# A change to a kernel

A Trainium2 kernel in Tile for eight cores. Each change is traced through the code before it is run; then its result is given, and at the end why.

## The inputs

From the reference program:

~~~python
kernel_name = 'mk_prb_d2_jaxref_r8_741ee9'
~~~

The reference program's inputs, by name, type and shape, before any split over the cores:

~~~text
L0_attn_x: bfloat16 [4, 1024, 128]
L0_attn_wq: bfloat16 [128, 128]
L0_attn_bq: bfloat16 [128]
L0_attn_wk: bfloat16 [128, 128]
L0_attn_bk: bfloat16 [128]
L0_attn_wv: bfloat16 [128, 128]
L0_attn_bv: bfloat16 [128]
L0_attn_wo: bfloat16 [128, 128]
L0_attn_bo: bfloat16 [128]
L0_ffn_router_w: bfloat16 [7, 128]
L0_ffn_routing_bias: bfloat16 [7]
L0_ffn_sw1: bfloat16 [352, 128]
L0_ffn_sw2: bfloat16 [128, 352]
L0_ffn_sw3: bfloat16 [352, 128]
L0_ffn_ew1: bfloat16 [7, 352, 128]
L0_ffn_ew2: bfloat16 [7, 128, 352]
L0_ffn_ew3: bfloat16 [7, 352, 128]
L1_attn_w_in: bfloat16 [384, 128]
L1_attn_b_in: bfloat16 [384]
L1_attn_w_out: bfloat16 [128, 128]
L1_attn_b_out: bfloat16 [128]
L1_ffn_theta: bfloat16 [128, 128]
L1_ffn_phi: bfloat16 [128, 128]
L1_ffn_theta_noise: bfloat16 [128, 128]
L1_ffn_phi_noise: bfloat16 [128, 128]
~~~

## The kernel

This version passes the check below.

~~~python
import math
import concourse.bass as bass
import concourse.tile as tile
from concourse import mybir
DT = mybir.dt
BF = DT.bfloat16
F32 = DT.float32
F32R = DT.float32r
F16 = DT.float16
OP = mybir.AluOpType
AF = mybir.ActivationFunctionType
AX = mybir.AxisListType
ET = mybir.EngineType
EPS = 1e-5
NH, HD, SL = 16, 8, 32
NE, IN = 8, 352
def input_shard_spec():
    return {"L0_attn_x": (("core_a", "core_b"), None, None)}
def kernel(tc, ins, outs):
    nc = tc.nc
    out = outs[0]
    V, S, G, T = nc.vector, nc.scalar, nc.gpsimd, nc.tensor
    with (
        tc.sbuf_pool(name="cst", bufs=1) as cp,
        tc.sbuf_pool(name="wk", bufs=2) as wk,
        tc.sbuf_pool(name="dpool", bufs=6) as dp,
        tc.psum_pool(name="ps_s", bufs=2) as pss,
        tc.psum_pool(name="ps_m", bufs=3) as psm,
        tc.psum_pool(name="ps_a", bufs=1) as psa,
        tc.manual_schedule(engines={ET.Activation}),
    ):
        _body(tc, nc, ins, out, V, S, G, T, cp, wk, dp, pss, psm, psa)
def _body(tc, nc, ins, out, V, S, G, T, cp, wk, dp, pss, psm, psa):
    def mm_tile(shape, dtype=F32):
        return psm.tile(shape, dtype, name="mm", tag="mm")
    x3 = ins["L0_attn_x"]
    xall = cp.tile([128, 8, 128], BF, name="xall")
    for i, eng in enumerate((nc.sync, nc.scalar)):
        eng.dma_start(out=xall[:, 4 * i:4 * i + 4, :], in_=x3[0, 512 * i:512 * i + 512, :].rearrange("(p c) d -> p c d", p=128))
    ident = cp.tile([128, 128], BF, name="ident")
    V.memset(ident[:], 1.0)
    G.affine_select(out=ident[:], in_=ident[:], compare_op=OP.is_equal, fill=0.0, base=0,
                    pattern=[[-1, 128]], channel_multiplier=1)
    vhalf = nc.vector.partition_id() % 2
    identf = cp.tile([128, 128], F32, name="identf")
    def load(name, shape, ap, eng, dtype=BF):
        t = cp.tile(shape, dtype, name=name)
        eng.dma_start(out=t[:], in_=ap)
        return t
    brow = cp.tile([1, 4, 128], BF, name="brow")
    wqk = cp.tile([128, 2, 128], BF, name="wqk")
    nc.scalar.dma_start(out=wqk[:, 0, :], in_=ins["L0_attn_wq"][:, :])
    nc.scalar.dma_start(out=wqk[:, 1, :], in_=ins["L0_attn_wk"][:, :])
    bias_in = lambda i, n, e: e.dma_start(out=brow[:, i, :], in_=ins["L0_attn_" + n][:].unsqueeze(0))
    bias_in(0, "bq", nc.scalar)
    bias_in(1, "bk", nc.scalar)
    S.preload_act_table(AF.Sqrt)
    early = dp.tile([128, 4096], F32R, name="early", tag="d")
    sq_q, sq_k = early[:, 0:512], early[:, 512:1536]
    selq, selk = (early[:, c:c + 512].rearrange("p (h s) -> p h s", s=SL) for c in (1536, 2048))
    w1n = early[:, 2560:3968].bitcast(BF).rearrange("p (b c) -> p b c", c=128)
    w32n = dp.tile([128, 2, 2816], BF, name="w32n", tag="d")
    w3n = w32n[:, 0].rearrange("p (b c) -> p b c", c=128)
    w2n = w32n[:, 1].rearrange("p (e i) -> p e i", i=IN)
    def load_rows(dst, shared, experts):
        e = experts.rearrange("e i c -> (e i) c")
        nc.sync.dma_start(out=dst[:, 0:19, :], in_=e[0:2432, :].rearrange("(b p) c -> p b c", p=128))
        nc.sync.dma_start(out=dst[0:32, 19, :], in_=e[2432:2464, :])
        nc.sync.dma_start(out=dst[32:128, 19, :], in_=shared[0:96, :])
        nc.sync.dma_start(out=dst[:, 20:22, :], in_=shared[96:352, :].rearrange("(b p) c -> p b c", p=128))
    load_rows(w1n, ins["L0_ffn_sw1"], ins["L0_ffn_ew1"])
    half = nc.sync.partition_id() % 2
    xown = cp.tile([128, 4, 128], BF, name="xown")
    nc.sync.dma_start(out=xown[:], in_=x3[0, bass.ds(half * 512, 512), :].rearrange("(p c) d -> p c d", p=128))
    ang = cp.tile([128, 4, 128], BF, name="ang")
    for i, n in enumerate(("theta", "phi", "theta_noise", "phi_noise")):
        nc.sync.dma_start(out=ang[:, i, :], in_=ins["L1_ffn_" + n][:, :])
    wv = load("wv", [128, 128], ins["L0_attn_wv"][:, :], nc.sync)
    bvc = load("bvc", [128, 1], ins["L0_attn_bv"][:].unsqueeze(1), nc.sync)
    bias_in(3, "bo", nc.sync)
    load_rows(w3n, ins["L0_ffn_sw3"], ins["L0_ffn_ew3"])
    nc.sync.dma_start(out=w2n[:, 0:7, :], in_=ins["L0_ffn_ew2"].rearrange("e c i -> c e i"))
    nc.sync.dma_start(out=w2n[:, 7, :], in_=ins["L0_ffn_sw2"][:, :])
    rw = load("rw", [7, 128], ins["L0_ffn_router_w"][:, :], nc.sync)
    rb = load("rb", [1, 7], ins["L0_ffn_routing_bias"][:].unsqueeze(0), nc.sync)
    wo = load("wo", [128, 128], ins["L0_attn_wo"][:, :], nc.sync)
    wv1 = cp.tile([128, 128], BF, name="wv1")
    bv1 = cp.tile([128, 1], BF, name="bv1")
    win = ins["L1_attn_w_in"].rearrange("(h r) c -> h r c", r=24)
    bin_ = ins["L1_attn_b_in"].rearrange("(h r) -> h r", r=24)
    for h in range(NH):
        nc.sync.dma_start(out=wv1[h * 8:h * 8 + 8, :], in_=win[h, 16:24, :])
        nc.sync.dma_start(out=bv1[h * 8:h * 8 + 8, :], in_=bin_[h, 16:24].unsqueeze(1))
    wout = load("wout", [128, 128], ins["L1_attn_w_out"][:, :], nc.sync)
    bout = load("bout", [1, 128], ins["L1_attn_b_out"][:].unsqueeze(0), nc.sync)
    eps_t = cp.tile([128, 1], F32, name="eps_t")
    V.memset(eps_t[:], EPS)
    wqs = cp.tile([128, NH, SL], BF, name="wqs")
    wks = cp.tile([128, NH, SL], BF, name="wks")
    bqs = cp.tile([1, NH, SL], BF, name="bqs")
    bks = cp.tile([1, NH, SL], BF, name="bks")
    zero = lambda t, e: e.memset(t.bitcast(DT.uint32), 0)
    zero(wqs[:], G)
    zero(wks[:], G)
    zero(bqs[:], G)
    zero(bks[:], G)
    G.memset(bqs[:, :, 9:10], 1.0)
    G.memset(bks[:, :, 8:9], 1.0)
    hind = cp.tile([128, NH], F32, name="hind")
    G.memset(hind[:], 1.0)
    G.affine_select(out=hind[:], in_=hind[:], compare_op=OP.is_ge, fill=0.0, base=0, pattern=[[-8, NH]],
                    channel_multiplier=1)
    G.affine_select(out=hind[:], in_=hind[:], compare_op=OP.is_ge, fill=0.0, base=7, pattern=[[8, NH]],
                    channel_multiplier=-1)
    G.memset(early[:, 1536:2560].bitcast(DT.uint32), 0)
    G.tensor_copy(out=selq[:, :, 8], in_=hind[:])
    G.tensor_copy(out=selk[:, :, 9], in_=hind[:])
    ones_r = cp.tile([1, 128], BF, name="ones_r")
    V.memset(ones_r[:], 1.0)
    G.tensor_copy(out=identf[:], in_=ident[:])
    ones_c = cp.tile([128, 128], BF, name="ones_c")
    G.memset(ones_c[:], 1.0)
    prio = cp.tile([128, 4, 7], F32, name="prio")
    for e in range(7):
        G.memset(prio[:, :, e:e + 1], float(8 - e))
    v_sb = cp.tile([128, 8, 168], BF, name="v_sb")
    vsl = v_sb[:, :, 0:144].rearrange("p c (h s) -> p c h s", s=9)
    G.memset(v_sb[:, :, 144:168], 0.0)
    G.memset(vsl[:, :, :, 8:9], 1.0)
    wt = mm_tile([128, 2, NH, HD], BF)
    T.transpose(wt[:, 0], wqk[:, 0, :], ident[:])
    T.transpose(wt[:, 1], wqk[:, 1, :], ident[:])
    wqkT = cp.tile([128, 2, 128], BF, name="wqkT")
    V.tensor_copy(out=wqkT[:].rearrange("p j (h d) -> p j h d", d=8), in_=wt[:])
    V.tensor_scalar(out=wqs[:, :, 0:8], in0=wt[:, 0], scalar1=-2.0, scalar2=None, op0=OP.mult)
    V.tensor_copy(out=wks[:, :, 0:8], in_=wt[:, 1])
    b8 = lambda i: brow[:, i, :].rearrange("o (h d) -> o h d", d=8)
    G.tensor_scalar(out=bqs[:, :, 0:8], in0=b8(0), scalar1=-2.0, scalar2=0.0, op0=OP.mult, op1=OP.add)
    G.tensor_copy(out=bks[:, :, 0:8], in_=b8(1))
    bcol_ps = mm_tile([128, 2, 5])
    for j, b in enumerate((bqs, bks)):
        for g in range(4):
            T.matmul(bcol_ps[:, j, g:g + 1], lhsT=b[:, 4 * g:4 * g + 4, :].rearrange("p h s -> p (h s)"),
                     rhs=ones_r[:, 0:1], start=True, stop=True)
        T.matmul(bcol_ps[:, j, 4:5], lhsT=brow[:, j, :], rhs=ones_r[:, 0:1], start=True, stop=True)
    bcol = cp.tile([128, 2, 5], F32, name="bcol")
    V.tensor_copy(out=bcol[:], in_=bcol_ps[:])
    def layernorm(x, n, tag, mv, rs):
        st = cp.tile([128, n, 6], F32, name="st" + tag)
        for c in range(n):
            V.bn_stats(out=st[:, c, :], in_=x[:, c, :])
        for c in range(n):
            V.bn_aggr(out=mv[:, c, :], in_=st[:, c, :])
        sd = cp.tile([128, n], F32, name="sd" + tag)
        S.activation(out=sd[:], in_=mv[:, :, 1], func=AF.Sqrt, bias=eps_t[:])
        V.reciprocal(rs, sd[:])
    def normalize(x, n, xn, mv, rs):
        for c in range(n):
            V.tensor_scalar(out=xn[:, c, :], in0=x[:, c, :], scalar1=mv[:, c, 0:1], scalar2=rs[:, c:c + 1],
                            op0=OP.subtract, op1=OP.mult)
    xn = cp.tile([128, 8, 128], BF, name="xn")
    xnT = cp.tile([128, 1024], BF, name="xnT")
    mv0 = cp.tile([128, 8, 2], F32, name="mv0")
    rs0 = cp.tile([128, 8], F32, name="rs0")
    for i in range(2):
        layernorm(xall[:, 4 * i:4 * i + 4, :], 4, "0%d" % i, mv0[:, 4 * i:4 * i + 4, :], rs0[:, 4 * i:4 * i + 4])
    for i in range(2):
        normalize(xall[:, 4 * i:4 * i + 4, :], 4, xn[:, 4 * i:4 * i + 4, :], mv0[:, 4 * i:4 * i + 4, :],
                  rs0[:, 4 * i:4 * i + 4])
        xt_ps = mm_tile([128, 4, 128], BF)
        for c in range(4):
            T.transpose(xt_ps[:, c, :], xn[:, 4 * i + c, :], ident[:])
        S.activation(out=xnT[:, 512 * i:512 * i + 512].rearrange("p (c t) -> p c t", c=4), in_=xt_ps[:], func=AF.Copy)
    xoT = cp.tile([128, 512], BF, name="xoT")
    V.tensor_copy(out=xoT[:], in_=xnT[:, bass.ds(vhalf * 512, 512)])
    q_sb = cp.tile([128, 4, 512], F32R, name="q_sb")
    k_sb = cp.tile([128, 4, 1024], F32R, name="k_sb")
    def xcols(j, c0):
        return xoT[:] if j == 0 else xnT[:, c0:c0 + 512]
    def square(dst, j, c0):
        ps = mm_tile([128, 512])
        T.matmul(ps[:], lhsT=wqkT[:, j, :], rhs=xcols(j, c0), start=True, stop=True)
        S.activation(out=dst, in_=ps[:], func=AF.Square, bias=bcol[:, j, 4:5])
    def project(dst, j, g, c0, sq):
        ps = mm_tile([128, 512])
        gs = lambda t: t[:, 4 * g:4 * g + 4, :].rearrange("p h s -> p (h s)")
        T.matmul(ps[:], lhsT=gs((wqs, wks)[j]), rhs=xcols(j, c0), start=True, stop=False)
        T.matmul(ps[:], lhsT=gs((selq, selk)[j]), rhs=sq, start=False, stop=True)
        V.tensor_scalar(out=dst, in0=ps[:], scalar1=bcol[:, j, g:g + 1], scalar2=None, op0=OP.add)
    def project_part(g, i):
        if i == 0:
            project(q_sb[:, g, :], 0, g, 0, sq_q)
        else:
            c0 = 512 * i - 512
            project(k_sb[:, g, c0:c0 + 512], 1, g, c0, sq_k[:, c0:c0 + 512])
    dts = {}
    def scores(a, g):
        d = dp.tile([128, 4, 8, 256], F16, name="d", tag="d")
        dts[a, g] = d
        for kp in range(4):
            for hp in range(2):
                ps = pss.tile([128, 2, 2, 256], F32, name="s", tag="s")
                for k2 in range(2):
                    for hh in range(2):
                        h = 2 * hp + hh
                        k0 = (2 * kp + k2) * 128
                        T.matmul(ps[:, hh, k2, :], lhsT=k_sb[32 * h:32 * h + 10, g, k0:k0 + 128],
                                 rhs=q_sb[32 * h:32 * h + 10, g, 256 * a:256 * a + 256], start=True, stop=True)
                V.tensor_scalar(out=d[:, 2 * hp:2 * hp + 2, 2 * kp:2 * kp + 2, :], in0=ps[:], scalar1=1e-12,
                                scalar2=None, op0=OP.max)
    def kview(t, k0, n):
        return t[:, :, k0:k0 + n, :]
    def sqrt_(a, g, k0=0, n=8):
        d = kview(dts[a, g], k0, n)
        S.activation(out=d, in_=d, func=AF.Sqrt)
    def exp_(a, g, k0=0, n=8):
        d = kview(dts[a, g], k0, n)
        S.activation(out=d.bitcast(BF), in_=d, func=AF.Exp, scale=-1.0)
    o_nat = [cp.tile([128, 2, 4, 32], BF, name="o_nat%d" % a) for a in range(2)]
    def attend(a, g):
        nn = psa.tile([128, 2, 256], F32, name="at", tag="at")
        num = nn[:, 0, :]
        nt = nn[:, 1, :].rearrange("p (c h s) -> p c h s", c=2, h=4)
        p = dts[a, g]
        for kc in range(8):
            for h in range(4):
                T.matmul(num[32 * h:32 * h + 32, :], lhsT=v_sb[:, kc, (4 * g + h) * 9:(4 * g + h) * 9 + 32], rhs=p[:, h, kc, :].bitcast(BF),
                         start=kc == 0, stop=kc == 7)
        ns = wk.tile([128, 256], F32, name="ns", tag="ns")
        V.tensor_copy(out=ns[:], in_=num)
        for c in range(2):
            T.transpose(nt[:, c].rearrange("p h s -> p (h s)"), ns[:, c * 128:c * 128 + 128], identf[:])
        r = wk.tile([128, 2, 4, 1], F32, name="r", tag="r")
        V.reciprocal(r[:], nt[:, :, :, 8:9])
        V.tensor_tensor(out=o_nat[a][:, :, g, :].rearrange("p c (h d) -> p c h d", d=8), in0=nt[:, :, :, 0:8],
                        in1=r[:].to_broadcast([128, 2, 4, 8]), op=OP.mult)
    a1 = wk.tile([128, 2, 128], F32, name="a1", tag="u")
    a2 = wk.tile([128, 2, 128], F32, name="a2", tag="u")
    a3 = wk.tile([128, 2, 128], F32, name="a3", tag="xg")
    MAGIC = 12582912.0
    G.tensor_tensor(out=a1[:], in0=ang[:, 0:2, :], in1=ang[:, 2:4, :], op=OP.add)
    G.tensor_scalar(out=a2[:], in0=a1[:], scalar1=1.0 / (2 * math.pi), scalar2=MAGIC, op0=OP.mult, op1=OP.add)
    G.tensor_scalar(out=a2[:], in0=a2[:], scalar1=-MAGIC, scalar2=0.0, op0=OP.add, op1=OP.add)
    G.tensor_scalar(out=a3[:], in0=a2[:], scalar1=-6.28125, scalar2=0.0, op0=OP.mult, op1=OP.add)
    G.tensor_tensor(out=a1[:], in0=a1[:], in1=a3[:], op=OP.add)
    G.tensor_scalar(out=a3[:], in0=a2[:], scalar1=-(2 * math.pi - 6.28125), scalar2=0.0, op0=OP.mult, op1=OP.add)
    G.tensor_tensor(out=a1[:], in0=a1[:], in1=a3[:], op=OP.add)
    G.tensor_scalar(out=a3[:], in0=a1[:], scalar1=3.1415925, scalar2=-3.1415925, op0=OP.min, op1=OP.max)
    w13T = cp.tile([128, 2, 22, 128], BF, name="w13T")
    fl = lambda j: w13T[:, j].rearrange("p b c -> p (b c)")
    def transpose_rows(j, src, ev):
        for b0 in range(0, 22, 8):
            n = min(8, 22 - b0)
            ps = mm_tile([128, 8, 128], BF)
            for b in range(n):
                T.transpose(ps[:, b, :], src[:, b0 + b, :], ident[:])
            ev(w13T[:, j, b0:b0 + n, :], ps[:, 0:n, :])
    transpose_rows(0, w1n, lambda o, i: V.tensor_copy(out=o, in_=i))
    square(sq_k[:, 0:512], 1, 0)
    square(sq_k[:, 512:1024], 1, 512)
    square(sq_q, 0, 0)
    for i in (1, 2, 0):
        project_part(0, i)
    for i in range(3):
        project_part(1, i)
    scores(0, 0)
    S.preload_act_table(AF.Silu)
    sl = cp.tile([128, 24, 512], BF, name="sl")
    for e in range(8):
        for ic in range(3):
            n = 128 if ic < 2 else 96
            r0 = e * IN + ic * 128
            h = mm_tile([128, 512])
            T.matmul(h[0:n, :], lhsT=fl(0)[:, r0:r0 + n], rhs=xoT[:], start=True, stop=True)
            S.activation(out=sl[0:n, 3 * e + ic, :], in_=h[0:n, :], func=AF.Silu)
    w1L = cp.tile([128, 3, 128], BF, name="w1L")
    sh = cp.tile([128, 128], F32, name="sh")
    S.activation(out=sh[:], in_=a3[:, 0, :], func=AF.Sin, scale=0.5)
    S.activation(out=w1L[:, 1, :], in_=a3[:, 1, :], func=AF.Sin)
    wvT = cp.tile([128, 128], BF, name="wvT")
    wv_ps = mm_tile([128, 128], BF)
    T.transpose(wv_ps[:], wv[:], ident[:])
    S.activation(out=wvT[:], in_=wv_ps[:], func=AF.Copy)
    for b in range(2):
        ps = mm_tile([128, 4, 128])
        for c in range(4):
            t0 = (4 * b + c) * 128
            T.matmul(ps[:, c, :], lhsT=xnT[:, t0:t0 + 128], rhs=wvT[:], start=True, stop=True)
        S.activation(out=vsl[:, 4 * b:4 * b + 4, :, 0:8],
                     in_=ps[:].rearrange("p c (h d) -> p c h d", d=8), func=AF.Copy)
    S.preload_act_table(AF.Sqrt)
    for i in range(3):
        project_part(2, i)
    scores(0, 1)
    for i in range(3):
        project_part(3, i)
    scores(0, 2)
    for k0 in range(0, 8, 2):
        sqrt_(0, 0, k0, 2)
    sqrt_(0, 1)
    sqrt_(0, 2)
    mv = cp.tile([128, 4, 2], F32, name="mv")
    rs = cp.tile([128, 4], F32, name="rs")
    xno = cp.tile([128, 4, 128], BF, name="xno")
    V.tensor_copy(out=mv[:], in_=mv0[:, bass.ds(vhalf * 4, 4), :])
    V.tensor_copy(out=rs[:], in_=rs0[:, bass.ds(vhalf * 4, 4)])
    V.tensor_copy(out=xno[:], in_=xn[:, bass.ds(vhalf * 4, 4), :])
    rw_ps = mm_tile([128, 8], BF)
    T.transpose(rw_ps[:, 0:7], rw[:], ident[0:7, 0:7])
    rwT = cp.tile([128, 7], BF, name="rwT")
    V.tensor_copy(out=rwT[:], in_=rw_ps[:, 0:7])
    xr_ps = mm_tile([128, 4, 128], BF)
    for c in range(4):
        T.transpose(xr_ps[:, c, :], xown[:, c, :], ident[:])
    xT = wk.tile([128, 4, 128], BF, name="xT", tag="ac")
    V.tensor_copy(out=xT[:], in_=xr_ps[:])
    lg_ps = mm_tile([128, 6, 7])
    for c in range(4):
        T.matmul(lg_ps[:, c, :], lhsT=xT[:, c, :], rhs=rwT[:], start=True, stop=True)
    T.matmul(lg_ps[:, 4, :], lhsT=ones_c[:], rhs=rwT[:], start=True, stop=True)
    T.matmul(lg_ps[:, 5, :], lhsT=ones_r[:, 0:128], rhs=rb[:], start=True, stop=True)
    lgs = cp.tile([128, 6, 7], F32, name="lgs")
    V.tensor_copy(out=lgs[:], in_=lg_ps[:])
    bc = lambda a: a.unsqueeze(2).to_broadcast([128, 4, 7])
    ebc = lambda a: a.to_broadcast([128, 4, 7])
    t47 = lambda n: cp.tile([128, 4, 7], F32, name=n)
    t4 = lambda n: cp.tile([128, 4], F32, name=n)
    la, lb, lc = t47("la"), t47("lb"), t47("lc")
    V.tensor_tensor(out=la[:], in0=bc(mv[:, :, 0]), in1=ebc(lgs[:, 4:5, :]), op=OP.mult)
    V.tensor_tensor(out=lb[:], in0=lgs[:, 0:4, :], in1=la[:], op=OP.subtract)
    V.tensor_tensor(out=lc[:], in0=lb[:], in1=bc(rs[:]), op=OP.mult)
    ld, le = t47("ld"), t47("le")
    V.tensor_tensor(out=ld[:], in0=lc[:], in1=ebc(lgs[:, 5:6, :]), op=OP.add)
    V.tensor_scalar(out=le[:], in0=ld[:], scalar1=50.0, scalar2=-50.0, op0=OP.min, op1=OP.max)
    transpose_rows(1, w3n, lambda o, i: V.tensor_copy(out=o, in_=i))
    w2T = cp.tile([128, 3, 8, 128], BF, name="w2T")
    for ic in range(3):
        n = 128 if ic < 2 else 96
        ps = mm_tile([128, 8, 128], BF)
        for e in range(8):
            T.transpose(ps[0:n, e, :], w2n[:, e, ic * 128:ic * 128 + n], ident[:])
        V.tensor_copy(out=w2T[0:n, ic], in_=ps[0:n])
    wT_ps = mm_tile([128, 2, 128], BF)
    T.transpose(wT_ps[:, 0, :], wo[:], ident[:])
    T.transpose(wT_ps[:, 1, :], wout[:], ident[:])
    woT2 = cp.tile([128, 2, 128], BF, name="woT2")
    V.tensor_copy(out=woT2[:], in_=wT_ps[:])
    woT, woutT = woT2[:, 0, :], woT2[:, 1, :]
    scores(0, 3)
    th, pr = t47("th"), t47("pr")
    S.activation(out=th[:], in_=le[:], func=AF.Tanh, scale=0.5)
    V.tensor_scalar(out=pr[:], in0=th[:], scalar1=0.5, scalar2=0.5, op0=OP.mult, op1=OP.add)
    pmx, eq, sc = t4("pmx"), t47("eq"), t47("sc")
    V.tensor_reduce(out=pmx[:], in_=pr[:], axis=AX.X, op=OP.max)
    V.tensor_tensor(out=eq[:], in0=pr[:], in1=bc(pmx[:]), op=OP.is_ge)
    V.tensor_tensor(out=sc[:], in0=eq[:], in1=prio[:], op=OP.mult)
    smx, oh = t4("smx"), t47("oh")
    V.tensor_reduce(out=smx[:], in_=sc[:], axis=AX.X, op=OP.max)
    V.tensor_tensor(out=oh[:], in0=sc[:], in1=bc(smx[:]), op=OP.is_equal)
    pt, tw, tw2, rt, pg = t4("pt"), t4("tw"), t4("tw2"), t4("rt"), t4("pg")
    V.tensor_scalar(out=pt[:], in0=pmx[:], scalar1=1e-8, scalar2=1.0 - 1e-8, op0=OP.max, op1=OP.min)
    V.tensor_scalar(out=tw[:], in0=pt[:], scalar1=0.5, scalar2=1e-8, op0=OP.add, op1=OP.add)
    V.tensor_scalar(out=tw2[:], in0=tw[:], scalar1=0.5, scalar2=2.0, op0=OP.max, op1=OP.min)
    V.reciprocal(rt[:], tw2[:])
    V.tensor_tensor(out=pg[:], in0=pt[:], in1=rt[:], op=OP.mult)
    gates = cp.tile([128, 4, 8], F32, name="gates")
    V.tensor_tensor(out=gates[:, :, 0:7], in0=oh[:], in1=bc(pg[:]), op=OP.mult)
    V.tensor_scalar(out=gates[:, :, 7], in0=rt[:], scalar1=0.5, scalar2=None, op0=OP.mult)
    for g in range(3):
        exp_(0, g)
        attend(0, g)
    scores(1, 0)
    scores(1, 1)
    facc = mm_tile([128, 4, 128])
    for e in range(8):
        xe = wk.tile([128, 4, 128], BF, name="xe", tag="xe")
        for c in range(4):
            G.tensor_scalar(out=xe[:, c, :], in0=xno[:, c, :], scalar1=gates[:, c, e:e + 1], scalar2=0.0,
                            op0=OP.mult, op1=OP.add)
        xg_ps = mm_tile([128, 4, 128], BF)
        for c in range(4):
            T.transpose(xg_ps[:, c, :], xe[:, c, :], ident[:])
        xg = wk.tile([128, 512], BF, name="xg", tag="xg")
        V.tensor_copy(out=xg[:].rearrange("p (c t) -> p c t", c=4), in_=xg_ps[:])
        for ic in range(3):
            n = 128 if ic < 2 else 96
            r0 = e * IN + ic * 128
            h = mm_tile([128, 512])
            T.matmul(h[0:n, :], lhsT=fl(1)[:, r0:r0 + n], rhs=xg[:], start=True, stop=True)
            ac = wk.tile([128, 512], BF, name="ac", tag="ac")
            V.tensor_tensor(out=ac[0:n, :], in0=h[0:n, :], in1=sl[0:n, 3 * e + ic, :], op=OP.mult)
            for c in range(4):
                T.matmul(facc[:, c, :], lhsT=ac[0:n, c * 128:c * 128 + 128], rhs=w2T[0:n, ic, e, :],
                         start=(e, ic, c) == (0, 0, 0), stop=(e, ic) == (7, 2), skip_group_check=True)
    ff = cp.tile([128, 4, 128], BF, name="ff")
    V.tensor_copy(out=ff[:], in_=facc[:])
    V.scalar_tensor_tensor(out=w1L[:, 0, :], in0=sh[:], scalar=-2.0, in1=sh[:], op0=OP.mult, op1=OP.mult)
    wf2 = mm_tile([128, 128])
    T.matmul(wf2[:], lhsT=wv1[:], rhs=woutT, start=True, stop=True)
    V.tensor_copy(out=w1L[:, 2, :], in_=wf2[:])
    bf_ps = mm_tile([1, 128])
    T.matmul(bf_ps[:], lhsT=bv1[:], rhs=woutT, start=True, stop=False)
    T.matmul(bf_ps[:], lhsT=ones_r[:, 0:1], rhs=bout[:], start=False, stop=True)
    bfold = cp.tile([1, 128], F32R, name="bfold")
    V.tensor_copy(out=bfold[:], in_=bf_ps[:])
    bo_ps = mm_tile([1, 128])
    T.matmul(bo_ps[:], lhsT=bvc[:], rhs=woT, start=True, stop=False)
    T.matmul(bo_ps[:], lhsT=ones_r[:, 0:1], rhs=brow[:, 3, :], start=False, stop=True)
    bofold = cp.tile([1, 128], F32R, name="bofold")
    V.tensor_copy(out=bofold[:], in_=bo_ps[:])
    y = [cp.tile([128, 2, 128], BF, name="y%d" % a) for a in range(2)]
    state = {}
    onesf = cp.tile([1, 128], F32R, name="onesf")
    V.tensor_copy(out=onesf[:], in_=ones_r[:, 0:128])
    def tail0(a):
        x1 = mm_tile([128, 2, 128])
        state[a] = x1
        for c in range(2):
            mm = lambda l, r, **kw: T.matmul(x1[:, c, :], lhsT=l, rhs=r, skip_group_check=True, **kw)
            mm(ident[:], xown[:, 2 * a + c, :], start=c == 0, stop=False)
            mm(ident[:], ff[:, 2 * a + c, :], start=False, stop=False)
            mm(onesf[:], bofold[:], start=False, stop=False)
    def tail1(a):
        x1 = state[a]
        ot_ps = mm_tile([128, 2, 128], BF)
        for c in range(2):
            T.transpose(ot_ps[:, c, :], o_nat[a][:, c].rearrange("p g s -> p (g s)"), ident[:])
        oT = wk.tile([128, 2, 128], BF, name="oT", tag="oT")
        V.tensor_copy(out=oT[:], in_=ot_ps[:])
        for c in range(2):
            T.matmul(x1[:, c, :], lhsT=oT[:, c, :], rhs=woT, start=False, stop=True, skip_group_check=True)
        xn2 = wk.tile([128, 2, 128], BF, name="xn2", tag="xn2")
        mv = cp.tile([128, 2, 2], F32, name="mv1%d" % a)
        rs = cp.tile([128, 2], F32, name="rs1%d" % a)
        layernorm(x1, 2, "1%d" % a, mv, rs[:])
        normalize(x1, 2, xn2, mv, rs)
        state[a] = x1, xn2
    def tail2(a):
        x1, xn2 = state[a]
        x2t_ps = mm_tile([128, 2, 128], BF)
        for c in range(2):
            T.transpose(x2t_ps[:, c, :], xn2[:, c, :], ident[:])
        xn2T = wk.tile([128, 2, 128], BF, name="xn2T", tag="xn2T")
        V.tensor_copy(out=xn2T[:], in_=x2t_ps[:])
        ri = mm_tile([128, 2, 256])
        for c in range(2):
            T.matmul(ri[:, c, :], lhsT=xn2T[:, c, :], rhs=w1L[:, 0:2, :].rearrange("p j o -> p (j o)"), start=True, stop=True)
        for c in range(2):
            T.matmul(x1[:, c, :], lhsT=xn2T[:, c, :], rhs=w1L[:, 2, :], start=False, stop=False, skip_group_check=True)
            T.matmul(x1[:, c, :], lhsT=onesf[:], rhs=bfold[:], start=False, stop=True, skip_group_check=True)
        sqr = wk.tile([128, 2, 256], F32, name="sqr", tag="u")
        S.activation(out=sqr[:], in_=ri[:], func=AF.Square)
        ssum = wk.tile([128, 2, 128], F32, name="ssum", tag="ac")
        V.tensor_tensor(out=ssum[:], in0=sqr[:, :, 0:128], in1=sqr[:, :, 128:256], op=OP.add)
        mag = wk.tile([128, 2, 128], F32, name="mag", tag="xg")
        S.activation(out=mag[:], in_=ssum[:], func=AF.Sqrt)
        V.tensor_tensor(out=y[a][:], in0=x1[:], in1=mag[:], op=OP.add)
    ovw = out.rearrange("b n d -> (b n) d").rearrange("(r p c) d -> p r c d", r=8, p=128)
    every = [sl[:, 4 * a:4 * a + 4, :].rearrange("p e (k f) -> p (e k) f", k=2) for a in range(2)]
    def gather(a):
        with tc.collective(replica_groups=[list(range(8))], shared_outs=[every[a]], sems=1) as cc:
            (recv,) = cc.sems
            cc.remote_dma_broadcast_einops(every[a], y[a][:].rearrange("p c d -> p (c d)"), remote_sem=recv,
                                           repeat="R p f -> S p R f")
            cc.wait_inc(recv, 16, acquire=[every[a]])
        for r in range(0, 8, 2):
            nc.sync.dma_start(
                out=ovw[:, r:r + 2, 2 * a:2 * a + 2, :],
                in_=every[a][:, r:r + 2, :].rearrange("p r (c d) -> p r c d", c=2))
    sqrt_(0, 3)
    sqrt_(1, 0)
    sqrt_(1, 1)
    exp_(0, 3)
    attend(0, 3)
    for g in range(2):
        exp_(1, g)
        attend(1, g)
    scores(1, 2)
    scores(1, 3)
    tail0(0)
    sqrt_(1, 2)
    tail1(0)
    sqrt_(1, 3, 0, 4)
    tail2(0)
    sqrt_(1, 3, 4, 4)
    gather(0)
    tail0(1)
    exp_(1, 2)
    attend(1, 2)
    for k0 in range(0, 8, 2):
        exp_(1, 3, k0, 2)
    attend(1, 3)
    S.preload_act_table(AF.Sqrt)
    tail1(1)
    tail2(1)
    gather(1)
~~~

## The check

Each version is built for the chip and then run in the instruction-level simulator with its race detector on. The run must end, and the outputs must be finite and agree with the reference within bounds. A version can fail by a data race, a semaphore race, a deadlock, NaN or inf, wrong values, a read of memory that it has not written, or a refusal by the build. The simulator fills memory that was never written with NaN and refuses most reads of bytes that still belong to an earlier tile. Tile gives a tile its slot at its first write; tiles of one tag take their slots in the order in which the code first writes them, while other ready work may be reordered; a deadlock over slots is found when the kernel is built. The race detector takes semaphore waits and drains, with what follows from them, as order. Queue order serves between TensorE's matmuls and transposes, except in the row-tile case below; on another engine it does not order a compute instruction's write after an earlier compute instruction's read, whatever the distance. It also counts as data races, when nothing orders them, two engines on one PSUM bank and 32-partition quadrant, reads included; two matmuls from different row tiles of one tiling mode into one bank and quadrant; and two Pool instructions in which different Q7 cores both read or both write the same 16 partitions, the cores being counted from each operand's start partition. A wait on an engine's compute instruction covers its earlier compute instructions. Most reads of SBUF or PSUM bytes last written under another tensor's name are refused, padding included.

## Change 1, to the kernel above

~~~diff
--- before.py
+++ after.py
@@ -137,14 +137,6 @@
     b8 = lambda i: brow[:, i, :].rearrange("o (h d) -> o h d", d=8)
     G.tensor_scalar(out=bqs[:, :, 0:8], in0=b8(0), scalar1=-2.0, scalar2=0.0, op0=OP.mult, op1=OP.add)
     G.tensor_copy(out=bks[:, :, 0:8], in_=b8(1))
-    bcol_ps = mm_tile([128, 2, 5])
-    for j, b in enumerate((bqs, bks)):
-        for g in range(4):
-            T.matmul(bcol_ps[:, j, g:g + 1], lhsT=b[:, 4 * g:4 * g + 4, :].rearrange("p h s -> p (h s)"),
-                     rhs=ones_r[:, 0:1], start=True, stop=True)
-        T.matmul(bcol_ps[:, j, 4:5], lhsT=brow[:, j, :], rhs=ones_r[:, 0:1], start=True, stop=True)
-    bcol = cp.tile([128, 2, 5], F32, name="bcol")
-    V.tensor_copy(out=bcol[:], in_=bcol_ps[:])
     def layernorm(x, n, tag, mv, rs):
         st = cp.tile([128, n, 6], F32, name="st" + tag)
         for c in range(n):
@@ -171,6 +163,14 @@
         for c in range(4):
             T.transpose(xt_ps[:, c, :], xn[:, 4 * i + c, :], ident[:])
         S.activation(out=xnT[:, 512 * i:512 * i + 512].rearrange("p (c t) -> p c t", c=4), in_=xt_ps[:], func=AF.Copy)
+    bcol_ps = mm_tile([128, 2, 5])
+    for j, b in enumerate((bqs, bks)):
+        for g in range(4):
+            T.matmul(bcol_ps[:, j, g:g + 1], lhsT=b[:, 4 * g:4 * g + 4, :].rearrange("p h s -> p (h s)"),
+                     rhs=ones_r[:, 0:1], start=True, stop=True)
+        T.matmul(bcol_ps[:, j, 4:5], lhsT=brow[:, j, :], rhs=ones_r[:, 0:1], start=True, stop=True)
+    bcol = cp.tile([128, 2, 5], F32, name="bcol")
+    V.tensor_copy(out=bcol[:], in_=bcol_ps[:])
     xoT = cp.tile([128, 512], BF, name="xoT")
     V.tensor_copy(out=xoT[:], in_=xnT[:, bass.ds(vhalf * 512, 512)])
     q_sb = cp.tile([128, 4, 512], F32R, name="q_sb")
@@ -193,46 +193,59 @@
         else:
             c0 = 512 * i - 512
             project(k_sb[:, g, c0:c0 + 512], 1, g, c0, sq_k[:, c0:c0 + 512])
+    UNITS = [((0, 1), (g,)) for g in range(4)] + [((c,), (g, g + 1)) for c in (2, 3) for g in (0, 2)]
     dts = {}
-    def scores(a, g):
-        d = dp.tile([128, 4, 8, 256], F16, name="d", tag="d")
-        dts[a, g] = d
+    def scores(u):
+        chunks, groups = UNITS[u]
+        nq, nh = 128 * len(chunks), 4 * len(groups)
+        q0 = 128 * chunks[0]
+        d = dp.tile([128, 8192], F16, name="d", tag="d")
+        dv = d[:].rearrange("p (h k q) -> p h k q", h=nh, k=8)
+        dts[u] = dv
         for kp in range(4):
             for hp in range(2):
-                ps = pss.tile([128, 2, 2, 256], F32, name="s", tag="s")
+                n2 = nh // 2
+                ps = pss.tile([128, 2, n2 // 2, 2, nq], F32, name="s", tag="s")
+                hs = [hp * n2 + i for i in range(n2)]
                 for k2 in range(2):
-                    for hh in range(2):
-                        h = 2 * hp + hh
+                    for i, h in enumerate(hs):
                         k0 = (2 * kp + k2) * 128
-                        T.matmul(ps[:, hh, k2, :], lhsT=k_sb[32 * h:32 * h + 10, g, k0:k0 + 128],
-                                 rhs=q_sb[32 * h:32 * h + 10, g, 256 * a:256 * a + 256], start=True, stop=True)
-                V.tensor_scalar(out=d[:, 2 * hp:2 * hp + 2, 2 * kp:2 * kp + 2, :], in0=ps[:], scalar1=1e-12,
-                                scalar2=None, op0=OP.max)
-    def kview(t, k0, n):
-        return t[:, :, k0:k0 + n, :]
-    def sqrt_(a, g, k0=0, n=8):
-        d = kview(dts[a, g], k0, n)
+                        p0, g = 32 * (h % 4), groups[h // 4]
+                        T.matmul(ps[:, i // (n2 // 2), i % (n2 // 2), k2, :], lhsT=k_sb[p0:p0 + 10, g, k0:k0 + 128],
+                                 rhs=q_sb[p0:p0 + 10, g, q0:q0 + nq], start=True, stop=True)
+                V.tensor_scalar(out=dv[:, hp * n2:hp * n2 + n2, 2 * kp:2 * kp + 2, :],
+                                in0=ps[:].rearrange("p a b k q -> p (a b) k q"), scalar1=1e-12, scalar2=None, op0=OP.max)
+    def sqrt_(u, k0=0, n=8):
+        d = dts[u][:, :, k0:k0 + n, :]
         S.activation(out=d, in_=d, func=AF.Sqrt)
-    def exp_(a, g, k0=0, n=8):
-        d = kview(dts[a, g], k0, n)
+    def exp_(u, k0=0, n=8):
+        d = dts[u][:, :, k0:k0 + n, :]
         S.activation(out=d.bitcast(BF), in_=d, func=AF.Exp, scale=-1.0)
-    o_nat = [cp.tile([128, 2, 4, 32], BF, name="o_nat%d" % a) for a in range(2)]
-    def attend(a, g):
+    o_nat = cp.tile([128, 4, 4, 32], BF, name="o_nat")
+    def attend(u):
+        chunks, groups = UNITS[u]
+        ng, nq = len(groups), 128 * len(chunks)
         nn = psa.tile([128, 2, 256], F32, name="at", tag="at")
-        num = nn[:, 0, :]
+        num = nn[:, 0, :].rearrange("p (g q) -> p g q", g=ng)
         nt = nn[:, 1, :].rearrange("p (c h s) -> p c h s", c=2, h=4)
-        p = dts[a, g]
+        p = dts[u]
         for kc in range(8):
-            for h in range(4):
-                T.matmul(num[32 * h:32 * h + 32, :], lhsT=v_sb[:, kc, (4 * g + h) * 9:(4 * g + h) * 9 + 32], rhs=p[:, h, kc, :].bitcast(BF),
-                         start=kc == 0, stop=kc == 7)
+            for i, g in enumerate(groups):
+                for h in range(4):
+                    v0 = (4 * g + h) * 9
+                    T.matmul(num[32 * h:32 * h + 32, i, :], lhsT=v_sb[:, kc, v0:v0 + 32], rhs=p[:, 4 * i + h, kc, :].bitcast(BF),
+                             start=kc == 0 and i == 0, stop=kc == 7, skip_group_check=True)
         ns = wk.tile([128, 256], F32, name="ns", tag="ns")
-        V.tensor_copy(out=ns[:], in_=num)
+        V.tensor_copy(out=ns[:], in_=nn[:, 0, :])
         for c in range(2):
             T.transpose(nt[:, c].rearrange("p h s -> p (h s)"), ns[:, c * 128:c * 128 + 128], identf[:])
         r = wk.tile([128, 2, 4, 1], F32, name="r", tag="r")
         V.reciprocal(r[:], nt[:, :, :, 8:9])
-        V.tensor_tensor(out=o_nat[a][:, :, g, :].rearrange("p c (h d) -> p c h d", d=8), in0=nt[:, :, :, 0:8],
+        if ng == 1:
+            o = o_nat[:, chunks[0]:chunks[0] + 2, groups[0], :]
+        else:
+            o = o_nat[:, chunks[0], groups[0]:groups[0] + 2, :]
+        V.tensor_tensor(out=o.rearrange("p c (h d) -> p c h d", d=8), in0=nt[:, :, :, 0:8],
                         in1=r[:].to_broadcast([128, 2, 4, 8]), op=OP.mult)
     a1 = wk.tile([128, 2, 128], F32, name="a1", tag="u")
     a2 = wk.tile([128, 2, 128], F32, name="a2", tag="u")
@@ -263,7 +276,7 @@
         project_part(0, i)
     for i in range(3):
         project_part(1, i)
-    scores(0, 0)
+    scores(0)
     S.preload_act_table(AF.Silu)
     sl = cp.tile([128, 24, 512], BF, name="sl")
     for e in range(8):
@@ -273,7 +286,7 @@
             h = mm_tile([128, 512])
             T.matmul(h[0:n, :], lhsT=fl(0)[:, r0:r0 + n], rhs=xoT[:], start=True, stop=True)
             S.activation(out=sl[0:n, 3 * e + ic, :], in_=h[0:n, :], func=AF.Silu)
-    w1L = cp.tile([128, 3, 128], BF, name="w1L")
+    w1L = cp.tile([128, 3, 128], F32R, name="w1L")
     sh = cp.tile([128, 128], F32, name="sh")
     S.activation(out=sh[:], in_=a3[:, 0, :], func=AF.Sin, scale=0.5)
     S.activation(out=w1L[:, 1, :], in_=a3[:, 1, :], func=AF.Sin)
@@ -291,14 +304,13 @@
     S.preload_act_table(AF.Sqrt)
     for i in range(3):
         project_part(2, i)
-    scores(0, 1)
+    scores(1)
     for i in range(3):
         project_part(3, i)
-    scores(0, 2)
     for k0 in range(0, 8, 2):
-        sqrt_(0, 0, k0, 2)
-    sqrt_(0, 1)
-    sqrt_(0, 2)
+        sqrt_(0, k0, 2)
+    sqrt_(1)
+    scores(2)
     mv = cp.tile([128, 4, 2], F32, name="mv")
     rs = cp.tile([128, 4], F32, name="rs")
     xno = cp.tile([128, 4, 128], BF, name="xno")
@@ -346,7 +358,7 @@
     woT2 = cp.tile([128, 2, 128], BF, name="woT2")
     V.tensor_copy(out=woT2[:], in_=wT_ps[:])
     woT, woutT = woT2[:, 0, :], woT2[:, 1, :]
-    scores(0, 3)
+    scores(3)
     th, pr = t47("th"), t47("pr")
     S.activation(out=th[:], in_=le[:], func=AF.Tanh, scale=0.5)
     V.tensor_scalar(out=pr[:], in0=th[:], scalar1=0.5, scalar2=0.5, op0=OP.mult, op1=OP.add)
@@ -366,11 +378,13 @@
     gates = cp.tile([128, 4, 8], F32, name="gates")
     V.tensor_tensor(out=gates[:, :, 0:7], in0=oh[:], in1=bc(pg[:]), op=OP.mult)
     V.tensor_scalar(out=gates[:, :, 7], in0=rt[:], scalar1=0.5, scalar2=None, op0=OP.mult)
-    for g in range(3):
-        exp_(0, g)
-        attend(0, g)
-    scores(1, 0)
-    scores(1, 1)
+    for u in range(2):
+        exp_(u)
+        attend(u)
+    scores(4)
+    scores(5)
+    onesf = cp.tile([1, 128], F32R, name="onesf")
+    V.tensor_copy(out=onesf[:], in_=ones_r[:, 0:128])
     facc = mm_tile([128, 4, 128])
     for e in range(8):
         xe = wk.tile([128, 4, 128], BF, name="xe", tag="xe")
@@ -398,99 +412,121 @@
     wf2 = mm_tile([128, 128])
     T.matmul(wf2[:], lhsT=wv1[:], rhs=woutT, start=True, stop=True)
     V.tensor_copy(out=w1L[:, 2, :], in_=wf2[:])
+    cen = cp.tile([128, 128], F32R, name="cen")
+    G.tensor_scalar(out=cen[:], in0=identf[:], scalar1=-1.0 / 128, scalar2=0.0, op0=OP.add, op1=OP.add)
+    wc_ps = mm_tile([128, 384])
+    T.matmul(wc_ps[:], lhsT=cen[:], rhs=w1L[:].rearrange("p j o -> p (j o)"), start=True, stop=True)
+    w1c = cp.tile([128, 384], F32R, name="w1c")
+    V.tensor_copy(out=w1c[:], in_=wc_ps[:])
     bf_ps = mm_tile([1, 128])
     T.matmul(bf_ps[:], lhsT=bv1[:], rhs=woutT, start=True, stop=False)
     T.matmul(bf_ps[:], lhsT=ones_r[:, 0:1], rhs=bout[:], start=False, stop=True)
     bfold = cp.tile([1, 128], F32R, name="bfold")
     V.tensor_copy(out=bfold[:], in_=bf_ps[:])
+    bb_ps = mm_tile([128, 128])
+    T.matmul(bb_ps[:], lhsT=onesf[:], rhs=bfold[:], start=True, stop=True)
+    bb = cp.tile([128, 128], F32, name="bb")
+    V.tensor_copy(out=bb[:], in_=bb_ps[:])
     bo_ps = mm_tile([1, 128])
     T.matmul(bo_ps[:], lhsT=bvc[:], rhs=woT, start=True, stop=False)
     T.matmul(bo_ps[:], lhsT=ones_r[:, 0:1], rhs=brow[:, 3, :], start=False, stop=True)
     bofold = cp.tile([1, 128], F32R, name="bofold")
     V.tensor_copy(out=bofold[:], in_=bo_ps[:])
-    y = [cp.tile([128, 2, 128], BF, name="y%d" % a) for a in range(2)]
+    y = cp.tile([128, 4, 128], BF, name="y")
     state = {}
-    onesf = cp.tile([1, 128], F32R, name="onesf")
-    V.tensor_copy(out=onesf[:], in_=ones_r[:, 0:128])
-    def tail0(a):
-        x1 = mm_tile([128, 2, 128])
-        state[a] = x1
-        for c in range(2):
-            mm = lambda l, r, **kw: T.matmul(x1[:, c, :], lhsT=l, rhs=r, skip_group_check=True, **kw)
-            mm(ident[:], xown[:, 2 * a + c, :], start=c == 0, stop=False)
-            mm(ident[:], ff[:, 2 * a + c, :], start=False, stop=False)
+    sl2 = sl[:].rearrange("p a b -> p (a b)")
+    room = [4096]
+    def tmp(n, w, dtype=F32):
+        o = room[0]
+        room[0] = o + 2 * n * w
+        return sl2[:, o:o + 2 * n * w].bitcast(dtype).rearrange("p (c d) -> p c d", c=n)
+    def tail0(cs):
+        x1 = mm_tile([128, len(cs), 128])
+        state[cs] = x1
+        for i, c in enumerate(cs):
+            mm = lambda l, r, **kw: T.matmul(x1[:, i, :], lhsT=l, rhs=r, skip_group_check=True, **kw)
+            mm(ident[:], xown[:, c, :], start=i == 0, stop=False)
+            mm(ident[:], ff[:, c, :], start=False, stop=False)
             mm(onesf[:], bofold[:], start=False, stop=False)
-    def tail1(a):
-        x1 = state[a]
-        ot_ps = mm_tile([128, 2, 128], BF)
-        for c in range(2):
-            T.transpose(ot_ps[:, c, :], o_nat[a][:, c].rearrange("p g s -> p (g s)"), ident[:])
-        oT = wk.tile([128, 2, 128], BF, name="oT", tag="oT")
+    def tail1(cs):
+        n = len(cs)
+        x1 = state[cs]
+        ot_ps = mm_tile([128, n, 128], BF)
+        for i, c in enumerate(cs):
+            T.transpose(ot_ps[:, i, :], o_nat[:, c].rearrange("p g s -> p (g s)"), ident[:])
+        oT = wk.tile([128, n, 128], BF, name="oT", tag="oT", padded_shape=[128, 3, 128])
         V.tensor_copy(out=oT[:], in_=ot_ps[:])
-        for c in range(2):
-            T.matmul(x1[:, c, :], lhsT=oT[:, c, :], rhs=woT, start=False, stop=True, skip_group_check=True)
-        xn2 = wk.tile([128, 2, 128], BF, name="xn2", tag="xn2")
-        mv = cp.tile([128, 2, 2], F32, name="mv1%d" % a)
-        rs = cp.tile([128, 2], F32, name="rs1%d" % a)
-        layernorm(x1, 2, "1%d" % a, mv, rs[:])
-        normalize(x1, 2, xn2, mv, rs)
-        state[a] = x1, xn2
-    def tail2(a):
-        x1, xn2 = state[a]
-        x2t_ps = mm_tile([128, 2, 128], BF)
-        for c in range(2):
-            T.transpose(x2t_ps[:, c, :], xn2[:, c, :], ident[:])
-        xn2T = wk.tile([128, 2, 128], BF, name="xn2T", tag="xn2T")
-        V.tensor_copy(out=xn2T[:], in_=x2t_ps[:])
-        ri = mm_tile([128, 2, 256])
-        for c in range(2):
-            T.matmul(ri[:, c, :], lhsT=xn2T[:, c, :], rhs=w1L[:, 0:2, :].rearrange("p j o -> p (j o)"), start=True, stop=True)
-        for c in range(2):
-            T.matmul(x1[:, c, :], lhsT=xn2T[:, c, :], rhs=w1L[:, 2, :], start=False, stop=False, skip_group_check=True)
-            T.matmul(x1[:, c, :], lhsT=onesf[:], rhs=bfold[:], start=False, stop=True, skip_group_check=True)
-        sqr = wk.tile([128, 2, 256], F32, name="sqr", tag="u")
-        S.activation(out=sqr[:], in_=ri[:], func=AF.Square)
-        ssum = wk.tile([128, 2, 128], F32, name="ssum", tag="ac")
-        V.tensor_tensor(out=ssum[:], in0=sqr[:, :, 0:128], in1=sqr[:, :, 128:256], op=OP.add)
-        mag = wk.tile([128, 2, 128], F32, name="mag", tag="xg")
-        S.activation(out=mag[:], in_=ssum[:], func=AF.Sqrt)
-        V.tensor_tensor(out=y[a][:], in0=x1[:], in1=mag[:], op=OP.add)
+        for i in range(n):
+            T.matmul(x1[:, i, :], lhsT=oT[:, i, :], rhs=woT, start=False, stop=True, skip_group_check=True)
+        x1s = tmp(n, 128)
+        V.tensor_copy(out=x1s, in_=x1[:])
+        mv = cp.tile([128, n, 2], F32, name="mv1%d" % cs[0])
+        rs = cp.tile([128, n], F32, name="rs1%d" % cs[0])
+        layernorm(x1, n, "1%d" % cs[0], mv, rs[:])
+        xt_ps = mm_tile([128, n, 128])
+        for i in range(n):
+            T.transpose(xt_ps[:, i, :], x1s[:, i, :], identf[:])
+        x1T = tmp(n, 128, F32R)
+        V.tensor_copy(out=x1T, in_=xt_ps[:])
+        z = tmp(n, 128)
+        G.tensor_tensor(out=z, in0=x1s, in1=bb[:].unsqueeze(1).to_broadcast([128, n, 128]), op=OP.add)
+        state[cs] = x1T, rs, z
+    def tail2(cs):
+        n = len(cs)
+        x1T, rs, z = state[cs]
+        ri = pss.tile([128, n, 256], F32, name="ri", tag="s")
+        f_ps = mm_tile([128, n, 128])
+        for i in range(n):
+            T.matmul(ri[:, i, :], lhsT=x1T[:, i, :], rhs=w1c[:, 0:256], start=True, stop=True)
+        for i in range(n):
+            T.matmul(f_ps[:, i, :], lhsT=x1T[:, i, :], rhs=w1c[:, 256:384], start=True, stop=True)
+        sqr = tmp(n, 256)
+        for i in range(n):
+            S.activation(out=sqr[:, i, :], in_=ri[:, i, :], func=AF.Square, scale=rs[:, i:i + 1])
+        ssum = sqr[:, :, 128:256]
+        V.tensor_tensor(out=ssum, in0=sqr[:, :, 0:128], in1=sqr[:, :, 128:256], op=OP.add)
+        z2 = z
+        for i in range(n):
+            V.scalar_tensor_tensor(out=z2[:, i, :], in0=f_ps[:, i, :], scalar=rs[:, i:i + 1], in1=z[:, i, :],
+                                   op0=OP.mult, op1=OP.add)
+        mag = sqr[:, :, 0:128]
+        S.activation(out=mag, in_=ssum, func=AF.Sqrt)
+        V.tensor_tensor(out=y[:, cs[0]:cs[0] + n, :], in0=z2, in1=mag, op=OP.add)
     ovw = out.rearrange("b n d -> (b n) d").rearrange("(r p c) d -> p r c d", r=8, p=128)
-    every = [sl[:, 4 * a:4 * a + 4, :].rearrange("p e (k f) -> p (e k) f", k=2) for a in range(2)]
-    def gather(a):
-        with tc.collective(replica_groups=[list(range(8))], shared_outs=[every[a]], sems=1) as cc:
+    def gather(cs):
+        n, c0 = len(cs), cs[0]
+        every = sl2[:, c0 * 1024:(c0 + n) * 1024].rearrange("p (r f) -> p r f", r=8)
+        with tc.collective(replica_groups=[list(range(8))], shared_outs=[every], sems=1) as cc:
             (recv,) = cc.sems
-            cc.remote_dma_broadcast_einops(every[a], y[a][:].rearrange("p c d -> p (c d)"), remote_sem=recv,
+            cc.remote_dma_broadcast_einops(every, y[:, c0:c0 + n, :].rearrange("p c d -> p (c d)"), remote_sem=recv,
                                            repeat="R p f -> S p R f")
-            cc.wait_inc(recv, 16, acquire=[every[a]])
-        for r in range(0, 8, 2):
-            nc.sync.dma_start(
-                out=ovw[:, r:r + 2, 2 * a:2 * a + 2, :],
-                in_=every[a][:, r:r + 2, :].rearrange("p r (c d) -> p r c d", c=2))
-    sqrt_(0, 3)
-    sqrt_(1, 0)
-    sqrt_(1, 1)
-    exp_(0, 3)
-    attend(0, 3)
-    for g in range(2):
-        exp_(1, g)
-        attend(1, g)
-    scores(1, 2)
-    scores(1, 3)
-    tail0(0)
-    sqrt_(1, 2)
-    tail1(0)
-    sqrt_(1, 3, 0, 4)
-    tail2(0)
-    sqrt_(1, 3, 4, 4)
-    gather(0)
-    tail0(1)
-    exp_(1, 2)
-    attend(1, 2)
+            cc.wait_inc(recv, 16, acquire=[every])
+        for r, eng in ((0, nc.sync), (4, nc.scalar)):
+            eng.dma_start(
+                out=ovw[:, r:r + 4, c0:c0 + n, :],
+                in_=every[:, r:r + 4, :].rearrange("p r (c d) -> p r c d", c=n))
+    for u in range(2, 6):
+        sqrt_(u)
+    for u in range(2, 6):
+        exp_(u)
+        attend(u)
+    scores(6)
+    scores(7)
+    A, B = (0, 1, 2), (3,)
+    tail0(A)
+    sqrt_(6)
+    tail1(A)
+    sqrt_(7, 0, 4)
+    tail2(A)
+    sqrt_(7, 4, 4)
+    gather(A)
+    tail0(B)
+    exp_(6)
+    attend(6)
     for k0 in range(0, 8, 2):
-        exp_(1, 3, k0, 2)
-    attend(1, 3)
+        exp_(7, k0, 2)
+    attend(7)
     S.preload_act_table(AF.Sqrt)
-    tail1(1)
-    tail2(1)
-    gather(1)
+    tail1(B)
+    tail2(B)
+    gather(B)
~~~

### Trace

1. The hunks, in order.
 - `bcol_ps`/`bcol` move behind the `xnT` transposes (tag "mm").
 - `scores/sqrt_/exp_/attend` take a unit `u` from `UNITS`. This touches the tag "d" tiles, the tag "s" PSUM layout, the tag "at" bank and one `o_nat`.
 - `w1L` becomes F32R.
 - The call order of scores and sqrt changes, and `onesf` moves earlier.
 - New names are `cen`, `wc_ps`, `w1c`, `bb_ps` and `bb`; `y` becomes one tile.
 - The tail gets scratch from `sl2` through `tmp`, `ri` in tag "s", and `f_ps`.
 - `gather` covers chunk sets A=(0,1,2) and B=(3,), and half of the output DMAs go on `nc.scalar`.

2. `bcol` move. It is written by `V.tensor_copy(out=bcol[:], in_=bcol_ps[:])` and first read in `square`, which the code calls later. `bqs`, `bks`, `brow` and `ones_r` are written above the new place. The "mm" tiles before it are `wt`, which ends with VectorE copies, and two `xt_ps`, which end with an Activation copy, so slots free normally. Closed.

3. "d" slots. The first writes run `early`, `w32n`, u0, u1, u2, u3, which fills six slots. u4 needs `early` back: its last readers are the `project` matmuls of `project_part(3, i)`, all before `scores(2)`. u5 needs `w32n`, last read by the `w2n` transposes, before `scores(3)`. u6 and u7 need u0 and u1, released by `attend(0)` and `attend(1)`. On the manual Activation queue `sqrt_` of 0 and 1 comes first, then Tanh, `exp_(0)`, `exp_(1)`, then `sqrt_` of 2 to 5. None of these waits on something behind it. The tile holds 8192 F16 = 16 KiB, as 4·8·256 did. Closed.

4. `scores`, units 0–3. `chunks=(0,1)`, one group: nq=256, nh=4, n2=2. `ps` is [128,2,1,2,256] F32, 4 KiB, two banks. The output index is `ps[:, i // 1, 0, k2, :]`. At hp=0, i=0 has p0=0 and goes to bank 0, and i=1 has p0=32 and goes to bank 1. At hp=1 rows 64 and 96 go to the two banks of the next slot. Each bank of one tile receives a single row tile. This is the former layout.

5. `scores`, units 4–7. `chunks=(2,)`, `groups=(0,1)`: nq=128, nh=8, n2=4. `ps` is [128,2,2,2,128]. One outer index is 2·2·128·4 = 2048 bytes, exactly one bank. For hp=0, hs=[0,1,2,3]:
 - i=0: p0=0, bank 0, bytes 0–511 for k2=0.
 - i=1: p0=32, bank 0, bytes 1024–1535.
 - i=2: p0=64, bank 1.
 - i=3: p0=96, bank 1.
 The output spans 128 partitions, so all four quadrants.

6. Does anything order i=0 and i=1 in bank 0? Both are matmuls with `lhsT=k_sb[p0:p0 + 10, g, ...]`: ten rows, hence one 32-row tile each, at rows 0 and 32, with the same mode and the same 128 columns. The Trainium skill's PSUM page states that different row tiles may not access one bank at the same time and that software must synchronise them. It reports the collision error at 4 or more fp32 columns, and here there are 128. The next issued instruction is the other row tile, with no engine between. The only consumer is `V.tensor_scalar(out=dv[...], in0=ps[:]...)`, after all eight matmuls. Tile gives two TensorE instructions queue order only, and that does not serve across row tiles. Disjoint columns do not help, since the unit of conflict is bank and quadrant. No line closes this. It repeats for bank 1 (rows 64 and 96), at k2=1, at every kp, and in u5, u6 and u7.

7. `attend`. `num` is 1 KiB of the one-bank `nn`. For two groups, kc=0, i=0 has start true in quadrant h and clears its bits; i=1 then finds them clear and overwrites; kc=1..7 add in both. Each h is its own quadrant and K=128, so no row tiles differ. `nt` is written after the copy to `ns`. The `o_nat` slices are [128,2,32] either way: chunks 0–1 at one g, or chunk 2 or 3 at g, g+1. Closed by `start=kc == 0 and i == 0`.

8. Is any new operand illegal? `cen` is written by Pool from `identf` in SBUF. `wc_ps` takes F32R on both sides, 384 fp32 = 1536 bytes, one bank. `bb_ps` takes `onesf` (now written earlier) and `bfold`, both F32R. `xt_ps` takes F32 `x1s` and `identf` into F32. `x1T` is written as F32R by VectorE. Pool's `z` reads only SBUF. Each VectorE instruction has at most one PSUM tensor (`f_ps`; `rs` is a pointer scalar). `ri` is 3 KiB in a 4 KiB "s" slot, with i=2 starting bank 1. No refusal shows.

9. Arithmetic. `cen` is I − 1/128, so x1·cen·W is the centred product, scaled by `rs` in Square and in `scalar_tensor_tensor`. `z` adds the bias row. This equals the old normalised form.

10. `tmp` bounds. A takes 768·3 + 1536 = 3840 elements from 4096, ending at 7936. B takes 1280, ending at 9216, below 12288. The gathers use 0–3071 and 3072–4095. There is no overlap, and the bytes carry the name `sl`.

11. "mm" in the tail: three slots hold x1(A), `ot_ps`, `xt_ps`; `f_ps` follows once one is read. x1(A) is last read by `bn_stats` and the `x1s` copy. The `nc.scalar` DMAs of gather A wait on recv before `exp_(6)`; no core's send for A depends on its own `exp_(6)`. No cycle appears.

12. SBUF: about 3.3 KiB are added in "cst" (`w1L` 768, `cen` 512, `w1c` 1536, `bb` 512), while "wk" loses `xn2`, `xn2T` and half of "u", about 4 KiB. Oversize is not indicated.

13. Weighing: construction, values and slots appear sound. Step 6 is present in program order with nothing between the two writes, so it does not depend on a lucky schedule. The expected first failure is a PSUM bank conflict between row tiles 0 and 32 in `scores(4)`.

Verdict before the run: it fails with a data race (chance of passing: 5 in 100).

### Result

The version failed with a data race.

~~~text
concourse.bass_interp.WorkerRaceCondition: Worker process crashed during simulation: 1 (exit code 1), 2 (exit code 1), 3 (exit code 1), 4 (exit code 1), 5 (exit code 1), 6 (exit code 1), 7 (exit code 1), 8 (exit code 1)
Worker 1 raised bass_rust.PsumBankConflict: PSUM bank conflict (core 0): PE WRITE(s_913) and the earlier PE WRITE(s_913) both use PSUM bank 0, partitions 0-31, and nothing orders them: the earlier instruction is PE instruction #439 and engine PE is only synchronized with PE instructions through #434. PSUM collision: two Tensor Engine matmuls from different row tiles (stationary operands at SBUF partitions 0 and 32, tiling mode 32x128) write the same PSUM bank quadrant (partitions 0-127 and 0-127) without ordering. The PE array runs different row tiles of one tiling mode concurrently; on trn2 t [cut]
Prior Instruction I-914 :  PE Matmult wait:S[DVE_88]>=99 out=[dt.float32@s_913_set:[[1024, 128], [1, 128]]] in=[dt.float32r@q_sb_307_set+256:[[2048, 10], [1, 128]], dt.float32r@k_sb_308_set:[[4096, 10], [1, 128]]] start_tensor_calc=True stop_tensor_calc=True tile_size=(32, 128) tile_position=(0, 0)  layer=timed_kernel
Current Instruction I-915 :  PE Matmult out=[dt.float32@s_913_set+256:[[1024, 128], [1, 128]]] in=[dt.float32r@q_sb_307_set+65792:[[2048, 10], [1, 128]], dt.float32r@k_sb_308_set+131072:[[4096, 10], [1, 128]]] start_tensor_calc=True stop_tensor_calc=True tile_size=(32, 128) tile_position=(32, 0)  layer=timed_kernel
Prior Instruction Traceback:
File "kernel.py", line 32, in kernel
_body(tc, nc, ins, out, V, S, G, T, cp, wk, dp, pss, psm, psa)
File "kernel.py", line 384, in _body
scores(4)
File "kernel.py", line 214, in scores
T.matmul(ps[:, i // (n2 // 2), i % (n2 // 2), k2, :], lhsT=k_sb[p0:p0 + 10, g, k0:k0 + 128],
Current I
~~~

## Trying a fix

Step 6 found it: instructions I-914 and I-915 of `scores(4)` write `s_913`, bank 0, from row tiles 0 and 32 (offset 256), unordered. The repair gives each bank one row tile, so head slots become row-major with groups inner, and `attend` must read that order.

~~~diff
--- before.py
+++ after.py
@@ -211,5 +211,5 @@
                     for i, h in enumerate(hs):
                         k0 = (2 * kp + k2) * 128
-                        p0, g = 32 * (h % 4), groups[h // 4]
+                        p0, g = 32 * (h // len(groups)), groups[h % len(groups)]
                         T.matmul(ps[:, i // (n2 // 2), i % (n2 // 2), k2, :], lhsT=k_sb[p0:p0 + 10, g, k0:k0 + 128],
                                  rhs=q_sb[p0:p0 + 10, g, q0:q0 + nq], start=True, stop=True)
@@ -234,5 +234,5 @@
                 for h in range(4):
                     v0 = (4 * g + h) * 9
-                    T.matmul(num[32 * h:32 * h + 32, i, :], lhsT=v_sb[:, kc, v0:v0 + 32], rhs=p[:, 4 * i + h, kc, :].bitcast(BF),
+                    T.matmul(num[32 * h:32 * h + 32, i, :], lhsT=v_sb[:, kc, v0:v0 + 32], rhs=p[:, ng * h + i, kc, :].bitcast(BF),
                              start=kc == 0 and i == 0, stop=kc == 7, skip_group_check=True)
         ns = wk.tile([128, 256], F32, name="ns", tag="ns")
~~~

For two groups, slots 0 and 1 now both use row tile 0 in bank 0, and slots 2 and 3 use tile 32 in bank 1; `hp=1` does the same with 64 and 96. For one group both indices are unchanged. `attend` reads slot `ng * h + i`, which matches. No tile grows. The remaining risk is the tail, which the first run never reached: a race around the gathers or the bounds under F32R. The arithmetic there appears sound. Chance of passing: 83 in 100.

The patched version was refused by the build.

~~~text
[INTERNAL_ERROR] [NCC_INLA001] Unhandled exception with message: === BIR verification failed ===
Reason: Instruction output is consumed by FP32r matmult I-361 but is not rounded to FP32r
Instruction: I-132
Opcode: DMACopy
Instruction Source: (DMACopy: I-132)Source Kernel "test_kernel:timed_kernel"File "kernel.py",line 67
~~~

### A second try, on top of the first

The simulator's bank conflict is not reported again; the build now refuses, though the patch touched only head order. I-132 is the DMA on line 67, `dst[:, 0:19, :]` in `load_rows`, and FP32r matmult I-361 counts as its consumer. The message prints no line for I-361. Of the two calls, only `load_rows(w1n, ...)` writes an F32R tile: `w1n` is a BF view of `early`, whose other columns feed the F32R matmuls of `project`. That I-361 is one of these is likely, not shown, and why the kernel above passed with it stays open. The change repeats the mix: `x1T` is an F32R view of `sl`, which holds BF data. A repair must keep raw BF data out of tensors that F32R matmuls read: `w1n` gets its own "d" tile, `x1T` goes into `k_sb`.

~~~diff
--- before.py
+++ after.py
@@ -59,5 +59,5 @@
     sq_q, sq_k = early[:, 0:512], early[:, 512:1536]
     selq, selk = (early[:, c:c + 512].rearrange("p (h s) -> p h s", s=SL) for c in (1536, 2048))
-    w1n = early[:, 2560:3968].bitcast(BF).rearrange("p (b c) -> p b c", c=128)
+    w1n = dp.tile([128, 22, 128], BF, name="w1n", tag="d")
     w32n = dp.tile([128, 2, 2816], BF, name="w32n", tag="d")
     w3n = w32n[:, 0].rearrange("p (b c) -> p b c", c=128)
@@ -467,5 +467,5 @@
         for i in range(n):
             T.transpose(xt_ps[:, i, :], x1s[:, i, :], identf[:])
-        x1T = tmp(n, 128, F32R)
+        x1T = k_sb[:, 0, 128 * cs[0]:128 * (cs[0] + n)].rearrange("p (c d) -> p c d", c=n)
         V.tensor_copy(out=x1T, in_=xt_ps[:])
         z = tmp(n, 128)
~~~

No DMA writes `early` any more, and `x1T` lies in a tensor that only VectorE writes, as F32R. Tag "d" gains a tile but no slot: `w1n` is free before `scores(0)`, `early` before `scores(2)`, `w32n` before `scores(3)`, so no cycle appears. `x1T` takes columns 0–383 and 384–511, after the last score matmuls. The main risk is that I-361 is another matmul; the tail remains unproved too. Chance of passing: 57 in 100.

The patched version passed the check.

The run confirms both patches together; it was not run on a chip. The bank conflict is cured by layout, with no order added. Which of the two later edits lifted the refusal is unproven, and I-361's line was guessed. "A repair must keep raw BF data out of tensors that F32R matmuls read" is too strong: the kernel above passes with `w1n` in `early`. `x1T` now also waits for the last matmuls that read group 0 of `k_sb`, those of `scores(6)`.

## Why change 1 failed

Two rules decide the case. By the message and the Trainium skill's PSUM page, different row tiles of one tiling mode may not write one bank and quadrant unordered; queue order and disjoint columns do not help. Before the change each bank of a score tile held one head, hence one row tile.

A chip would be harmed: the page measured the collision error with four or more fp32 columns, and here there are 128.

The second rule is the build's: what a DMA from a kernel input writes and an FP32r matmult consumes must have been rounded to FP32r by that DMA. The refused output is a DMA of raw weights on line 67, and a DMA between BF tensors rounds nothing. The unchanged kernel passes with the same DMA into `early`, so the mixing of dtypes in that tile alone does not explain the refusal. The runs bear out only that separate storage for `w1n` and for `x1T`, taken together, removes it; which matmul was meant stays open.

The trace in hindsight. The forecast was right for the first failure, and for its real cause: step 6 decided it, on the layout that step 5 computed. Once the heads were reordered, the build refused a DMA output consumed by an FP32r matmult. Step 8 went through the operands of the new F32R matmuls and ended with "No refusal shows"; it looked at none of the raw data stored in the tensors of which F32R operands are views, and step 13's "construction ... sound" rests on that. The patched version passed, so with its edits the slots, the space, the values and the tail of steps 3 and 7 to 12 hold as far as the check sees, with `w1n` and `x1T` placed elsewhere than steps 3 and 10 counted them.

To carry over. When heads or groups are repacked into a multi-bank PSUM tile fed by matmuls with few contraction rows, compute for each bank the start partitions of the stationary operands that write it; each 32-partition quadrant of a bank should see one row tile of a tiling mode between waits. When a change adds F32R operands, also ask what else is written into the tensors of which they are views, raw DMA data included.
